# A change to a kernel

A Trainium2 kernel in Tile for eight cores. Each change is traced through the code before it is run; then its result is given, and at the end why.

## The inputs

From the reference program:

~~~python
kernel_name = 'mk_macaron_d1_jaxref_r8_432e40'
_drawn_inputs = setup_float32
def setup_float32(seed: int=0):
    np.random.seed(seed)
    _w = jnp.asarray
    def _L0_attn_setup():
        import jax, jax.numpy as jnp
        import numpy as np
        B, S = (2, 128)
        HIDDEN = 256
        NUM_K, NUM_V = (16, 32)
        DK, DV = (128, 128)
        KCONV = 4
        EPS = 1e-06
        KEY_DIM = NUM_K * DK
        VAL_DIM = NUM_V * DV
        RATIO = NUM_V // NUM_K
        def _l2norm(x):
            return x * jax.lax.rsqrt(jnp.sum(x * x, axis=-1, keepdims=True) + 1e-06)
        key = jax.random.key(0)
        ks = jax.random.split(key, 8)
        sc = lambda k, shape, s=0.02: jax.random.normal(k, shape, jnp.float32) * s
        return {'hidden_states': jax.random.normal(ks[0], (B, S, HIDDEN), jnp.float32), 'W_qkvz': sc(ks[1], (HIDDEN, 2 * KEY_DIM + 2 * VAL_DIM)), 'W_ba': sc(ks[2], (HIDDEN, 2 * NUM_V)), 'conv_weight': sc(ks[3], (2 * KEY_DIM + VAL_DIM, KCONV), 0.1), 'A_log': jnp.log(jax.random.uniform(ks[4], (NUM_V,), jnp.float32, 0.001, 16.0)), 'dt_bias': jnp.ones((NUM_V,), jnp.float32), 'norm_weight': jnp.ones((DV,), jnp.float32), 'W_out': sc(ks[5], (VAL_DIM, HIDDEN))}
    _L0_attn_in = _L0_attn_setup()
    def _L0_ffn_setup():
        import jax, jax.numpy as jnp
        import numpy as np
        E = 8
        TOP_K = 2
        D = 256
        M = 896
        B, S = (2, 256)
        key = jax.random.key(0)
        kx, kg, k1, k2, k3 = jax.random.split(key, 5)
        x = jax.random.normal(kx, (B, S, D), dtype=jnp.float32)
        gate_w = jax.random.normal(kg, (D, E), dtype=jnp.float32) / np.sqrt(D)
        w1 = jax.random.normal(k1, (E, D, M), dtype=jnp.float32) / np.sqrt(D)
        w2 = jax.random.normal(k2, (E, M, D), dtype=jnp.float32) / np.sqrt(M)
        w3 = jax.random.normal(k3, (E, D, M), dtype=jnp.float32) / np.sqrt(D)
        return {'x': x, 'gate_w': gate_w, 'w1': w1, 'w2': w2, 'w3': w3}
    _L0_ffn_in = _L0_ffn_setup()
    _d = {'L0_attn_hidden_states': _L0_attn_in['hidden_states'], 'L0_attn_W_qkvz': _L0_attn_in['W_qkvz'], 'L0_attn_W_ba': _L0_attn_in['W_ba'], 'L0_attn_conv_weight': _L0_attn_in['conv_weight'], 'L0_attn_A_log': _L0_attn_in['A_log'], 'L0_attn_dt_bias': _L0_attn_in['dt_bias'], 'L0_attn_norm_weight': _L0_attn_in['norm_weight'], 'L0_attn_W_out': _L0_attn_in['W_out'], 'L0_ffn_gate_w': _L0_ffn_in['gate_w'], 'L0_ffn_w1': _L0_ffn_in['w1'], 'L0_ffn_w2': _L0_ffn_in['w2'], 'L0_ffn_w3': _L0_ffn_in['w3']}
    _x0 = _d['L0_attn_hidden_states']
    _d['L0_attn_hidden_states'] = jax.random.normal(jax.random.fold_in(jax.random.key(0), 1), (8, 256, 256), dtype=_x0.dtype)
    del _x0
    return _d
def setup_float32(seed=0):
    import zlib
    import numpy as np
    out = dict(_drawn_inputs(seed))
    spreads = {'L0_attn_dt_bias': (1.0, 0.6), 'L0_attn_norm_weight': (1.0, 0.6)}
    factors = {'L0_attn_W_ba': 8.0, 'L0_attn_A_log': 4.494}
    for name, (base, spread) in spreads.items():
        noise = np.random.default_rng([zlib.crc32(name.encode()), seed]).standard_normal(out[name].shape)
        drawn = base * np.exp(spread * noise) if base else spread * noise
        out[name] = jnp.asarray(drawn.astype(out[name].dtype))
    for name, factor in factors.items():
        out[name] = (out[name] * factor).astype(out[name].dtype)
    return out
def setup_inputs():
    return {k: jnp.asarray(v).astype(jnp.bfloat16) for k, v in setup_float32(0).items()}
~~~

## The kernel

This version passes the check below.

~~~python
import numpy as np
import ml_dtypes
import concourse.bass as bass
import concourse.tile as tile
from concourse import mybir
F = mybir.dt.float32
B = mybir.dt.bfloat16
U32 = mybir.dt.uint32
I32 = mybir.dt.int32
OP = mybir.AluOpType
AF = mybir.ActivationFunctionType
AX = mybir.AxisListType
CAP = 96
NE = 8
NRES = 2
NEG = -30000.0
def input_shard_spec():
    return {"L0_attn_hidden_states": (("core_a", "core_b", "hbm"), None, None)}
def _consts():
    p = np.arange(128)[:, None]
    f = np.arange(128)[None, :]
    ident = (p == f)
    tri_i = (p <= f)
    tri_s = (p < f)
    ones = np.ones((128, 128))
    negm = np.where(f < p, NEG, 0.0)
    m1 = -((p // 16) == 2 * (f[:, :64] // 16) + 1).astype(np.float32)
    m2 = -((p // 32) == 2 * (f[:, :64] // 32) + 1).astype(np.float32)
    eye16 = np.tile(np.eye(16).reshape(1, 256), (128, 1))
    blob = np.concatenate([ident, tri_s, tri_i, ones, negm, m1, m2, eye16, -1.0 * (p >= 64), (p % 32) == f[:, :32]], axis=1)
    return blob.astype(ml_dtypes.bfloat16)
def kernel(tc: tile.TileContext, ins: dict, outs: list) -> None:
    nc = tc.nc
    PE, V, S, G, SY = nc.tensor, nc.vector, nc.scalar, nc.gpsimd, nc.sync
    hid = ins["L0_attn_hidden_states"]
    wq, wba, cwt = ins["L0_attn_W_qkvz"], ins["L0_attn_W_ba"], ins["L0_attn_conv_weight"]
    alog, dtb, nw, wo = ins["L0_attn_A_log"], ins["L0_attn_dt_bias"], ins["L0_attn_norm_weight"], ins["L0_attn_W_out"]
    gw, w1, w2, w3 = ins["L0_ffn_gate_w"], ins["L0_ffn_w1"], ins["L0_ffn_w2"], ins["L0_ffn_w3"]
    out = outs[0]
    ctab = nc.inline_tensor(_consts())
    itab = nc.inline_tensor(np.tile(np.concatenate([np.arange(CAP) - 512.0, np.arange(8)])[None, :], (128, 1)).astype(np.float32))
    with tc.sbuf_pool(name="const", bufs=1) as cp, tc.sbuf_pool(name="wts", bufs=1) as wp:
        x0b = cp.tile([128, 2, 256], B, name="x0b")
        SY.dma_start(out=x0b[:], in_=hid[0].rearrange("(b p) d -> p b d", p=128))
        cst = cp.tile([128, 1057], B, name="cst")
        SY.dma_start(out=cst[:], in_=ctab[:])
        gwt = cp.tile([128, 2, 8], B, name="gwt")
        SY.dma_start(out=gwt[:], in_=gw[:, :].rearrange("(k p) e -> p k e", p=128))
        iot = cp.tile([128, CAP + 8], F, name="iot")
        SY.dma_start(out=iot[:], in_=itab[:])
        ident, tri_s, tri_i, ones, negm = (cst[:, 128 * i:128 * i + 128] for i in range(5))
        lm1, lm2, eye16, ind = cst[:, 640:704], cst[:, 704:768], cst[:, 768:1024], cst[0:96, 1025:1057]
        iota = iot[:, 0:CAP]
        iota8 = iot[:, CAP:CAP + 8]
        cwr = cp.tile([64, 512], B, name="cwr")
        SY.dma_start(out=cwr[:], in_=cwt[:, :].rearrange("(b p) j -> b (p j)", p=128))
        def load_expert(pool, e, eng):
            a = pool.tile([128, 2, 896], B, name=f"w1_{e}")
            eng.dma_start(out=a[:], in_=w1[e].rearrange("(k p) m -> p k m", p=128))
            c = pool.tile([128, 2, 896], B, name=f"w3_{e}")
            eng.dma_start(out=c[:], in_=w3[e].rearrange("(k p) m -> p k m", p=128))
            b = pool.tile([128, 7, 256], B, name=f"w2_{e}")
            eng.dma_start(out=b[:], in_=w2[e].rearrange("(k p) d -> p k d", p=128))
            return a, b, c
        resident = [load_expert(wp, e, SY) for e in range(NRES)]
        wbat = cp.tile([128, 2, 64], B, name="wbat")
        alb = cp.tile([128, 32], B, name="alb")
        dtt = cp.tile([128, 32], B, name="dtt")
        nwb = cp.tile([128, 1], B, name="nwb")
        def load_small():
            SY.dma_start(out=wbat[:], in_=wba[:, :].rearrange("(k p) e -> p k e", p=128))
            SY.dma_start(out=alb[:], in_=alog[:].rearrange("(o n) -> o n", o=1).to_broadcast([128, 32]))
            SY.dma_start(out=dtt[:], in_=dtb[:].rearrange("(o n) -> o n", o=1).to_broadcast([128, 32]))
            SY.dma_start(out=nwb[:], in_=nw[:].rearrange("(p o) -> p o", o=1))
        xa = cp.tile([128, 2, 256], F, name="xa")
        xb = cp.tile([128, 2, 256], F, name="xb")
        xc = cp.tile([128, 2, 256], B, name="xc")
        def rsqrt(dst, src, tmp):
            V.tensor_scalar(dst.bitcast(I32), src.bitcast(I32), -0.5, 1597463007.0, OP.mult, OP.add)
            for _ in range(2):
                V.tensor_tensor(tmp, dst, dst, OP.mult)
                V.scalar_tensor_tensor(tmp, tmp, -0.5, src, OP.mult, OP.mult)
                V.scalar_tensor_tensor(dst, tmp, 1.5, dst, OP.add, OP.mult)
        def layernorm(x, pool, psp, tag, bufs=1, tpool=None):
            st = pool.tile([128, 2, 6], F, name="ln_st", tag="ln_st")
            mv = pool.tile([128, 2, 2], F, name="ln_mv", tag="ln_mv")
            rs = pool.tile([128, 2, 1], F, name="ln_rs", tag="ln_rs")
            xn = (tpool or pool).tile([128, 2, 256], F, name="ln_xn", tag="oz" if tpool else "ln_xn")
            hi = (tpool or pool).tile([128, 2, 256], B, name="ln_hi", tag="ozT" if tpool else "ln_hi")
            lo = (tpool or pool).tile([128, 2, 256], B, name="ln_lo", tag="ozT" if tpool else "ln_lo")
            for b in range(2):
                V.bn_stats(st[:, b], x[:, b])
                V.bn_aggr(mv[:, b], st[:, b])
            vv = pool.tile([128, 2, 1], F, name="ln_vv", tag="ln_vv")
            V.tensor_scalar(vv[:], mv[:, :, 1:2], 1e-5, None, OP.add)
            tm = pool.tile([128, 2, 1], F, name="ln_tm", tag="ln_tm")
            rsqrt(rs[:], vv[:], tm[:])
            for b in range(2):
                V.tensor_scalar(xn[:, b], x[:, b], mv[:, b, 0:1], rs[:, b], OP.subtract, OP.mult)
            V.tensor_copy(hi[:], xn[:])
            V.tensor_tensor(lo[:], xn[:], hi[:], OP.subtract)
            xT = pool.tile([128, 2, 2, 256], B, name="ln_xT", tag="ln_xT")
            for s, src in ((0, hi), (1, lo)):
                tp = psp.tile([128, 2, 256], B, name="ln_tp", tag=tag, bufs=bufs)
                for k in range(2):
                    for b in range(2):
                        PE.transpose(tp[:, k, 128 * b:128 * b + 128], src[:, b, 128 * k:128 * k + 128], ident)
                if s == 0:
                    V.tensor_copy(xT[:, s], tp[:])
                else:
                    S.activation(xT[:, s], tp[:], AF.Copy)
            return hi, xT
        def moe(x, xout, extra):
            with tc.sbuf_pool(name="ffn", bufs=1, reuse_waits="tile") as fp, tc.sbuf_pool(name="ffh", bufs=2, reuse_waits="tile") as hp, \
                    tc.psum_pool(name="fps", bufs=1, reuse_waits="tile") as psp:
                wts = resident + extra
                w1t, w2t, w3t = ([w[i] for w in wts] for i in range(3))
                hi, xT = layernorm(x, fp, psp, "misc")
                lg_ps = psp.tile([128, 2, 8], F, name="lg_ps", tag="misc")
                for b in range(2):
                    for i, (s, k) in enumerate([(0, 0), (0, 1), (1, 0), (1, 1)]):
                        PE.matmul(lg_ps[:, b], lhsT=xT[:, s, k, 128 * b:128 * b + 128], rhs=gwt[:, k], start=(i == 0), stop=(i == 3))
                lg = fp.tile([128, 2, 8], F, name="lg")
                V.tensor_copy(lg[:], lg_ps[:])
                mx = fp.tile([128, 2, 8], F, name="mx")
                ix = fp.tile([128, 2, 8], U32, name="ix")
                for b in range(2):
                    V.max(mx[:, b], lg[:, b])
                    V.max_index(ix[:, b], mx[:, b], lg[:, b])
                ixf = fp.tile([128, 2, 2], F, name="ixf")
                V.tensor_copy(ixf[:], ix[:, :, 0:2])
                df = fp.tile([128, 2, 1], F, name="df")
                V.tensor_tensor(df[:], mx[:, :, 0:1], mx[:, :, 1:2], OP.subtract)
                th = fp.tile([128, 2, 1], F, name="th")
                S.activation(th[:], df[:], AF.Tanh, scale=0.5)
                wgt = fp.tile([128, 2, 2], F, name="wgt")
                V.tensor_scalar(wgt[:, :, 0:1], th[:], 0.25, 0.25, OP.mult, OP.add)
                V.tensor_scalar(wgt[:, :, 1:2], th[:], -0.25, 0.25, OP.mult, OP.add)
                m1 = fp.tile([128, 2, 8], F, name="m1")
                m2 = fp.tile([128, 2, 8], F, name="m2")
                msk = fp.tile([128, 2, 8], B, name="msk")
                i8 = iota8[:, None, :].to_broadcast([128, 2, 8])
                V.tensor_tensor(m1[:], i8, ixf[:, :, 0:1].to_broadcast([128, 2, 8]), OP.is_equal)
                V.tensor_tensor(m2[:], i8, ixf[:, :, 1:2].to_broadcast([128, 2, 8]), OP.is_equal)
                V.tensor_tensor(msk[:], m1[:], m2[:], OP.add)
                ps_pos = psp.tile([128, 2, 8], F, name="ps_pos", tag="misc")
                PE.matmul(ps_pos[:, 0], lhsT=tri_s, rhs=msk[:, 0], start=True, stop=True)
                PE.matmul(ps_pos[:, 1], lhsT=ones, rhs=msk[:, 0], start=True, stop=False)
                PE.matmul(ps_pos[:, 1], lhsT=tri_s, rhs=msk[:, 1], start=False, stop=True)
                pos = fp.tile([128, 2, 8], F, name="pos")
                V.scalar_tensor_tensor(pos[:], msk[:], -512.0, ps_pos[:], OP.mult, OP.add)
                Pm = fp.tile([128, 2, 8, CAP], B, name="Pm")
                for b in range(2):
                    V.tensor_tensor(Pm[:, b], iota[:, None, :].to_broadcast([128, 8, CAP]),
                                    pos[:, b, :, None].to_broadcast([128, 8, CAP]), OP.is_equal)
                G.tensor_tensor(m1[:], m1[:], wgt[:, :, 0:1].to_broadcast([128, 2, 8]), OP.mult)
                G.tensor_tensor(m2[:], m2[:], wgt[:, :, 1:2].to_broadcast([128, 2, 8]), OP.mult)
                wt = fp.tile([128, 2, 8], B, name="wt")
                G.tensor_tensor(wt[:], m1[:], m2[:], OP.add)
                Pw = fp.tile([128, 2, 8, CAP], B, name="Pw")
                for b in range(2):
                    G.tensor_tensor(Pw[:, b], Pm[:, b], wt[:, b, :, None].to_broadcast([128, 8, CAP]), OP.mult)
                xg = fp.tile([128, 2, 8 * CAP], B, name="xg")
                HW = 4 * CAP
                for hcol in range(2):
                    for k in range(2):
                        gp = psp.tile([128, HW], F, name="gp", tag="h", bufs=4)
                        for b in range(2):
                            PE.matmul(gp[:], lhsT=hi[:, b, 128 * k:128 * k + 128],
                                      rhs=Pm[:, b, 4 * hcol:4 * hcol + 4].rearrange("p e c -> p (e c)"), start=(b == 0), stop=(b == 1))
                        if k == 0:
                            V.tensor_copy(xg[:, k, HW * hcol:HW * hcol + HW], gp[:])
                        else:
                            S.activation(xg[:, k, HW * hcol:HW * hcol + HW], gp[:], AF.Copy)
                PwT = fp.tile([CAP, 8, 256], B, name="PwT")
                ye = fp.tile([CAP, 8, 256], B, name="ye")
                for e in range(NE):
                    sl = slice(CAP * e, CAP * e + CAP)
                    hT = hp.tile([128, 7, CAP], B, name="hT", tag="hT")
                    sg = hp.tile([128, 7, CAP], B, name="sg", tag="sg")
                    for m0, mn in ((0, 4), (4, 3)):
                        p1 = psp.tile([128, 4, CAP], F, name="p1", tag="h", bufs=4)
                        p3 = psp.tile([128, 4, CAP], F, name="p3", tag="h", bufs=4)
                        for m in range(mn):
                            for k in range(2):
                                PE.matmul(p1[:, m], lhsT=w1t[e][:, k, 128 * (m0 + m):128 * (m0 + m) + 128], rhs=xg[:, k, sl], start=(k == 0), stop=(k == 1))
                        for m in range(mn):
                            for k in range(2):
                                PE.matmul(p3[:, m], lhsT=w3t[e][:, k, 128 * (m0 + m):128 * (m0 + m) + 128], rhs=xg[:, k, sl], start=(k == 0), stop=(k == 1))
                        S.activation(sg[:, m0:m0 + mn], p1[:, 0:mn], AF.Silu)
                        V.tensor_tensor(hT[:, m0:m0 + mn], p3[:, 0:mn], sg[:, m0:m0 + mn], OP.mult)
                    tpw = psp.tile([CAP, 256], B, name="tpw", tag="misc")
                    for b in range(2):
                        PE.transpose(tpw[:, 128 * b:128 * b + 128], Pw[:, b, e], ident)
                    V.tensor_copy(PwT[:, e], tpw[:])
                    yp = psp.tile([CAP, 256], F, name="yp", tag="y", bufs=1)
                    for m in range(7):
                        PE.matmul(yp[:], lhsT=hT[:, m], rhs=w2t[e][:, m], start=(m == 0), stop=(m == 6))
                    S.activation(ye[:, e], yp[:], AF.Copy)
                for b in range(2):
                    cb = psp.tile([128, 256], F, name="cb", tag=f"cb{b}")
                    for e in range(NE):
                        PE.matmul(cb[:], lhsT=PwT[:, e, 128 * b:128 * b + 128], rhs=ye[:, e], start=(e == 0), stop=(e == NE - 1))
                    V.tensor_tensor(xout[:, b], cb[:], x[:, b], OP.add)
        with tc.psum_pool(name="cps", bufs=1, reuse_waits="tile") as cps:
            cwp = cps.tile([128, 4, 64], B, name="cwp")
            for j in range(4):
                PE.transpose(cwp[:, j], cwr[:].rearrange("b (p j) -> b j p", j=4)[:, j], ident[0:64, 0:64])
            cw = cp.tile([128, 4, 64], F, name="cw")
            V.tensor_copy(cw[:], cwp[:])
        with tc.sbuf_pool(name="wx1", bufs=1, side="right") as wx:
            extra = [load_expert(wx, e, SY) for e in range(NRES, NE)]
            load_small()
            moe(x0b, xa, extra)
        with tc.sbuf_pool(name="ap", bufs=1, reuse_waits="tile") as ap, tc.sbuf_pool(name="a2", bufs=2, reuse_waits="tile") as a2, \
                tc.psum_pool(name="aps", bufs=1, reuse_waits="tile") as psp, \
                tc.tile_pool(name="scr", bufs=2, space=bass.MemoryType.DRAM) as dpool, \
                tc.tile_pool(name="zscr", bufs=1, space=bass.MemoryType.DRAM) as zpool:
            upg = tc.sbuf_pool(name="up", bufs=1, side="right", reuse_waits="tile")
            up = upg.__enter__()
            hi, xT = layernorm(xa, ap, psp, "m", 6, a2)
            Dm = up.tile([128, 16, 2, 2, 128], B, name="Dm")
            nwf = ap.tile([128, 1], F, name="nwf")
            V.tensor_copy(nwf[:], nwb[:])
            n4 = negm[:, None, :].to_broadcast([128, 4, 128])
            def decay(h):
                dp = psp.tile([128, 4, 128], F, name="dp", tag="n", bufs=2)
                for u in range(4):
                    v, c = u // 2, u % 2
                    hd = ind[:, 2 * h + v:2 * h + v + 1].to_broadcast([96, 128])
                    PE.matmul(dp[:, u], lhsT=hd, rhs=GT[:, 0, c], start=True, stop=False)
                    PE.matmul(dp[:, u], lhsT=GT[:, 1, c], rhs=hd, start=False, stop=True)
                dc = up.tile([128, 4, 128], F, name="dc", tag="dc", bufs=2)
                V.tensor_scalar(dc[:], dp[:], 0.0, None, OP.min)
                S.activation(Dm[:, h].rearrange("p v c i -> p (v c) i"), dc[:], AF.Exp)
            NY = 4
            ybuf = [up.tile([128, 4, 260], B, name=f"ysb{i}") for i in range(NY)]
            for i in range(NY):
                G.memset(ybuf[i][:, :, 0:3], 0.0)
            WS = 16512
            def diag(t):
                return t[:].rearrange("w (b x) -> (w b) x", x=2064)[:, 0:2048].rearrange("l (r c) -> l r c", c=128)[:, :, 0:16]
            ztile = a2.tile([128, 16, 128], B, name="X", tag="X", bufs=2)
            G.memset(ztile[:], 0.0)
            zscr = []
            for i in range(2):
                zscr.append([zpool.tile([16, WS], B, name=f"zscr{i}{x}") for x in range(2)])
                for x in range(2):
                    SY.dma_start(out=zscr[i][x][:, 0:16384].rearrange("w (p i) -> p w i", i=128), in_=ztile[:])
            Gs = []
            for i in range(2):
                g1 = ap.tile([128, 2, 4, 4, 2, 16], B, name=f"G1_{i}")
                g2 = ap.tile([128, 2, 4, 2, 2, 32], B, name=f"G2_{i}")
                g3 = ap.tile([128, 2, 4, 64], B, name=f"G3_{i}")
                G.memset(g1[:], 0.0)
                G.memset(g2[:], 0.0)
                Gs.append((g1, g2, g3))
            nm3 = ap.tile([128, 1], F, name="nm3")
            V.tensor_copy(nm3[:], cst[:, 1024:1025])
            def proj(h, which, eng):
                if which == 0:
                    Wh = up.tile([128, 2, 512], B, name="Wh", tag="Wh", bufs=3)
                    SY.dma_start(out=Wh[:], in_=wq[:, 768 * h:768 * h + 512].rearrange("(k p) m -> p k m", p=128))
                    proj.W[h] = Wh
                Wh = proj.W[h]
                y = ybuf[h % NY]
                yp = psp.tile([128, 2, 256], F, name="yp", tag="m", bufs=6)
                for j in range(2):
                    i = 2 * which + j
                    for k in range(2):
                        PE.matmul(yp[:, j], lhsT=Wh[:, k, 128 * i:128 * i + 128], rhs=xT[:, 0, k], start=(k == 0), stop=(k == 1))
                dst = y[:, 2 * which:2 * which + 2, 3:259]
                if eng == "v":
                    V.tensor_copy(dst, yp[:])
                else:
                    S.activation(dst, yp[:], AF.Copy)
            proj.W = {}
            for h in range(3):
                proj(h, 0, 'v')
                proj(h, 1, 's')
            ba = psp.tile([128, 2, 64], F, name="ba", tag="m", bufs=6)
            for c in range(2):
                for i, (s, k) in enumerate([(0, 0), (0, 1), (1, 0), (1, 1)]):
                    PE.matmul(ba[:, c], lhsT=xT[:, s, k, 128 * c:128 * c + 128], rhs=wbat[:, k], start=(i == 0), stop=(i == 3))
            z = ap.tile([128, 2, 2, 32], F, name="gz")
            ba4 = ba[:].rearrange("p c (h r) -> p c h r", r=4)
            for c in range(2):
                V.tensor_tensor(z[:, 0, c].rearrange("p (h r) -> p h r", r=2), ba4[:, c, :, 2:4],
                                dtt[:].rearrange("p (h r) -> p h r", r=2), OP.add)
                V.tensor_scalar(z[:, 1, c].rearrange("p (h r) -> p h r", r=2), ba4[:, c, :, 0:2], -1.0, None, OP.mult)
            az = ap.tile([128, 2, 2, 32], F, name="az")
            V.scalar_tensor_tensor(az[:], z[:], -1.0, z[:], OP.mult, OP.max)
            S.activation(az[:], az[:], AF.Exp, scale=-1.0)
            S.activation(az[:], az[:], AF.Ln, bias=1.0)
            sp = ap.tile([128, 2, 2, 32], F, name="sp")
            V.scalar_tensor_tensor(sp[:], z[:], 0.0, az[:], OP.max, OP.add)
            ea = ap.tile([128, 32], F, name="ea")
            S.activation(ea[:], alb[:], AF.Exp)
            gg = ap.tile([128, 2, 32], F, name="gg")
            V.tensor_tensor(gg[:], sp[:, 0], ea[:, None, :].to_broadcast([128, 2, 32]), OP.mult)
            V.tensor_scalar(gg[:], gg[:], -1.0, -88.0, OP.mult, OP.max)
            gs = ap.tile([128, 2, 2, 32], B, name="gs")
            V.tensor_copy(gs[:, 0], gg[:])
            V.tensor_tensor(gs[:, 1], gg[:], gs[:, 0], OP.subtract)
            gc = psp.tile([128, 2, 32], F, name="gc", tag="m", bufs=6)
            for s in range(2):
                PE.matmul(gc[:], lhsT=tri_i, rhs=gs[:, s], start=(s == 0), stop=(s == 1))
            GB = ap.tile([128, 2, 2, 32], F, name="GB")
            V.tensor_copy(GB[:, 0], gc[:])
            V.scalar_tensor_tensor(GB[:, 1], gc[:], -1.0, sp[:, 1], OP.mult, OP.subtract)
            GS = ap.tile([128, 2, 2, 3, 32], B, name="GS")
            V.tensor_copy(GS[:, :, :, 0], GB[:])
            V.tensor_tensor(GB[:], GB[:], GS[:, :, :, 0], OP.subtract)
            V.tensor_copy(GS[:, :, :, 1], GB[:])
            V.tensor_tensor(GS[:, :, :, 2], GB[:], GS[:, :, :, 1], OP.subtract)
            gt = psp.tile([96, 2, 2, 128], B, name="gt", tag="n", bufs=2)
            for k in range(2):
                for c in range(2):
                    PE.transpose(gt[:, k, c], GS[:, k, c].rearrange("p s h -> p (s h)"), ident)
            GT = ap.tile([96, 2, 2, 128], B, name="GT")
            V.tensor_copy(GT[:], gt[:])
            eG = ap.tile([128, 32], F, name="eG")
            S.activation(eG[:], gc[:, 1], AF.Exp)
            nG = ap.tile([128, 32], F, name="nG")
            V.tensor_scalar(nG[:], eG[:], -1.0, None, OP.mult)
            def hip(f):
                with tc.high_priority():
                    f()
            class Pair:
                pass
            def pair_steps(p):
                o = Pair()
                og, pq = groups[p // 2], p % 2
                tA = (0, 2, 4.5, 7, 8.5, 10.5)
                nb = 2 * T + 23 + p * TC - p * T
                H = (2 * p, 2 * p + 1)
                st = []
                def pre():
                    o.dg = []
                    for q, h in enumerate(H):
                        dg = up.tile([128, 4, 4, 128], B, name="dg", tag="dg", bufs=4)
                        for i, bk in enumerate([h, 16 + h, 32 + 2 * h, 33 + 2 * h]):
                            G.affine_select(out=dg[:, i], in_=cw[:, :, bk:bk + 1].to_broadcast([128, 4, 128]), pattern=[[0, 4], [1, 128]],
                                            compare_op=OP.is_equal, fill=0.0, base=0, channel_multiplier=-1)
                        o.dg.append(dg)
                st.append((-T, pre))
                if p >= (NY + 1) // 2:
                    for q, h in enumerate(H):
                        st.append((0 + q, lambda h=h: proj(h, 0, "s")))
                        st.append((0.5 + q, lambda h=h: proj(h, 1, "v")))
                def convqk():
                    o.kq = [a2.tile([128, 2, 2, 128], B, name=f"kq{c}", tag=f"kq{c}", bufs=(2, 6)[c]) for c in range(2)]
                    o.sq = up.tile([128, 2, 2, 2, 128], B, name="sq", tag="sq", bufs=1)
                    for q, h in enumerate(H):
                        y = ybuf[h % NY]
                        qp = psp.tile([128, 2, 256], F, name="qp", tag="m", bufs=6)
                        for i in range(2):
                            for t in range(4):
                                PE.matmul(qp[:, 1 - i], lhsT=o.dg[q][:, i, t], rhs=y[:, i, t:t + 256], start=(t == 0), stop=(t == 3))
                        for c in range(2):
                            S.activation(o.kq[c][:, q], qp[:].rearrange("p k (c t) -> p k c t", c=2)[:, :, c], AF.Silu)
                            V.tensor_tensor(o.sq[:, q, c], o.kq[c][:, q], o.kq[c][:, q], OP.mult)
                st.append((tA[1], convqk))
                def convv():
                    o.vt = a2.tile([128, 2, 2, 256], B, name="vt", tag="vt", bufs=6)
                    for q, h in enumerate(H):
                        y = ybuf[h % NY]
                        vp = psp.tile([128, 2, 2, 128], F, name="vp", tag="m", bufs=6)
                        for c in range(2):
                            for v in range(2):
                                for t in range(4):
                                    PE.matmul(vp[:, c, v], lhsT=y[:, 2 + v, 128 * c + t:128 * c + t + 128], rhs=o.dg[q][:, 2 + v, t], start=(t == 0), stop=(t == 3))
                        S.activation(o.vt[:, q], vp[:].rearrange("p c v d -> p c (v d)"), AF.Silu)
                st.append((tA[2], convv))
                def zproj():
                    o.zs = a2.tile([128, 2, 2, 256], B, name="zs", tag="zs", bufs=2)
                    for q in range(2):
                        zp = psp.tile([128, 2, 256], F, name="zp", tag="m", bufs=6)
                        for c in range(2):
                            for k in range(2):
                                PE.matmul(zp[:, c], lhsT=xT[:, 0, k, 128 * c:128 * c + 128], rhs=o.Wz[:, q, k], start=(k == 0), stop=(k == 1))
                        S.activation(o.zs[:, q], zp[:], AF.Silu)
                st.append((nb + 3, zproj))
                def ldz():
                    o.Wz = a2.tile([128, 2, 2, 256], B, name="Wz", tag="Wz", bufs=2)
                    for q, h in enumerate(H):
                        SY.dma_start(out=o.Wz[:, q], in_=wq[:, 768 * h + 512:768 * h + 768].rearrange("(k p) m -> p k m", p=128))
                st.append((nb - 10, ldz))
                def norms():
                    np_ = psp.tile([128, 2, 2, 2], F, name="np", tag="m", bufs=6)
                    for q in range(2):
                        for c in range(2):
                            for i in range(2):
                                PE.matmul(np_[:, q, c, i:i + 1], lhsT=o.sq[:, q, c, i], rhs=ones[:, 0:1], start=True, stop=True)
                    o.ss = a2.tile([128, 2, 2, 2], F, name="ss", tag="ss", bufs=7)
                    V.tensor_scalar(o.ss[:], np_[:], 1e-6, None, OP.add)
                    o.ik2 = a2.tile([128, 2, 2, 1], F, name="ik2", tag="ik2")
                    V.reciprocal(o.ik2[:], o.ss[:, :, :, 0:1])
                    nk = a2.tile([128, 2, 2, 1], F, name="nk", tag="nk")
                    tm = a2.tile([128, 2, 2, 1], F, name="tm", tag="tm")
                    rsqrt(nk[:], o.ss[:, :, :, 0:1], tm[:])
                    V.tensor_tensor(nk[:], nk[:], o.ss[:, :, :, 0:1], OP.mult)
                    for q in range(2):
                        for c in range(2):
                            V.tensor_scalar(o.vt[:, q, c], o.vt[:, q, c], nk[:, q, c], None, OP.mult)
                st.append((tA[3], norms))
                def kkqk():
                    o.U = a2.tile([128, 2, 4, 128], B, name="U", tag="U", bufs=6)
                    o.P = a2.tile([128, 2, 4, 128], B, name="P", tag="P", bufs=6)
                    o.kt = a2.tile([128, 2, 128], B, name="kt", tag="kt", bufs=6)
                    o.dl = a2.tile([128, 2, 2, 1], F, name="dl", tag="dl", bufs=6)
                    km = up.tile([128, 2, 2, 2, 128], B, name="km", tag="km", bufs=1)
                    for q, h in enumerate(H):
                        sp2 = psp.tile([128, 2, 2, 128], F, name="sp2", tag="m", bufs=6)
                        for c in range(2):
                            PE.matmul(sp2[:, c].rearrange("p a b -> p (a b)"), lhsT=o.kq[c][:, q, 0], rhs=o.kq[c][:, q].rearrange("p a b -> p (a b)"), start=True, stop=True)
                        for c in range(2):
                            S.activation(km[:, q, c].rearrange("p a b -> p (a b)"), sp2[:, c].rearrange("p a b -> p (a b)"), AF.Copy, scale=o.ik2[:, q, c])
                        for v in range(2):
                            V.tensor_tensor(o.U[:, q, 2 * v:2 * v + 2], km[:, q, :, 0], Dm[:, h, v], OP.mult)
                            G.tensor_tensor(o.P[:, q, 2 * v:2 * v + 2], km[:, q, :, 1], Dm[:, h, v], OP.mult)
                        G.affine_select(out=o.P[:, q], in_=o.P[:, q], pattern=[[0, 4], [1, 128]], compare_op=OP.is_ge, fill=0.0, base=0, channel_multiplier=-1)
                        G.tensor_copy(o.dl[:, q], Dm[:, h, :, 0, 127:128])
                    kp = psp.tile([128, 2, 128], B, name="kp", tag="m", bufs=6)
                    for q in range(2):
                        PE.transpose(kp[:, q], o.kq[0][:, q, 0], ident)
                    for q in range(2):
                        S.activation(o.kt[:, q], kp[:, q], AF.Copy, scale=o.ik2[:, q, 0])
                st.append((tA[5], kkqk))
                def dump():
                    if pq == 0:
                        og.scr = dpool.tile([16, WS], B, name="scr", tag="scr")
                    SY.dma_start(out=og.scr[8 * pq:8 * pq + 8, 0:16384].rearrange("w (p i) -> p w i", i=128),
                                 in_=o.U[:].rearrange("p q u i -> p (q u) i"))
                st.append((tA[5] + 0.2, lambda: hip(dump)))
                def l1(q):
                    g1 = Gs[p % 2][0]
                    w0 = 8 * pq + 4 * q
                    Xh = og.X[:, w0:w0 + 4].rearrange("p u (a x c) -> p u a x c", x=2, c=16)
                    Zh = og.Z[:, w0:w0 + 4].rearrange("p u (a x c) -> p u a x c", x=2, c=16)
                    gp = psp.tile([128, 4, 4, 16], F, name="gp", tag="n", bufs=2)
                    for u in range(4):
                        PE.matmul(gp[:, u], lhsT=o.U[:, q, u], rhs=Xh[:, u, :, 0, :], start=True, stop=True)
                    V.tensor_tensor(g1[:, q, :, :, 0, :], gp[:], lm1.rearrange("p (a c) -> p a c", c=16)[:, None].to_broadcast([128, 4, 4, 16]), OP.mult)
                def l1b(q):
                    g1 = Gs[p % 2][0]
                    w0 = 8 * pq + 4 * q
                    Xh = og.X[:, w0:w0 + 4].rearrange("p u (a x c) -> p u a x c", x=2, c=16)
                    Zh = og.Z[:, w0:w0 + 4].rearrange("p u (a x c) -> p u a x c", x=2, c=16)
                    xp = psp.tile([128, 4, 3, 16], F, name="xp", tag="n", bufs=2)
                    for u in range(4):
                        PE.matmul(xp[:, u], lhsT=og.Z[:, w0 + u], rhs=g1[:, q, u, 0:3, 0, :], start=True, stop=True)
                    zp = psp.tile([128, 4, 4, 16], F, name="zpn", tag="n", bufs=2)
                    for u in range(4):
                        PE.matmul(zp[:, u], lhsT=ident, rhs=Zh[:, u, :, 1, :], start=True, stop=False)
                        PE.matmul(zp[:, u], lhsT=g1[:, q, u].rearrange("p a x c -> p (a x c)"), rhs=Zh[:, u, :, 1, :], start=False, stop=True)
                    V.tensor_tensor(Xh[:, :, 0:3, 0, :], xp[:], Xh[:, :, 0:3, 0, :], OP.add)
                    S.activation(Zh[:, :, :, 1, :], zp[:], AF.Copy)
                def l2(q):
                    g2 = Gs[p % 2][1]
                    w0 = 8 * pq + 4 * q
                    Xh = og.X[:, w0:w0 + 4].rearrange("p u (a x c) -> p u a x c", x=2, c=32)
                    gp = psp.tile([128, 4, 2, 32], F, name="gp", tag="n", bufs=2)
                    for u in range(4):
                        PE.matmul(gp[:, u], lhsT=o.U[:, q, u], rhs=Xh[:, u, :, 0, :], start=True, stop=True)
                    V.tensor_tensor(g2[:, q, :, :, 0, :], gp[:], lm2.rearrange("p (a c) -> p a c", c=32)[:, None].to_broadcast([128, 4, 2, 32]), OP.mult)
                def l2b(q):
                    g2 = Gs[p % 2][1]
                    w0 = 8 * pq + 4 * q
                    Xh = og.X[:, w0:w0 + 4].rearrange("p u (a x c) -> p u a x c", x=2, c=32)
                    Zh = og.Z[:, w0:w0 + 4].rearrange("p u (a x c) -> p u a x c", x=2, c=32)
                    xp = psp.tile([128, 4, 32], F, name="xp", tag="n", bufs=2)
                    for u in range(4):
                        PE.matmul(xp[:, u], lhsT=og.Z[:, w0 + u], rhs=g2[:, q, u, 0, 0, :], start=True, stop=True)
                    zp = psp.tile([128, 4, 2, 32], F, name="zpn", tag="n", bufs=2)
                    for u in range(4):
                        PE.matmul(zp[:, u], lhsT=ident, rhs=Zh[:, u, :, 1, :], start=True, stop=False)
                        PE.matmul(zp[:, u], lhsT=g2[:, q, u].rearrange("p a x c -> p (a x c)"), rhs=Zh[:, u, :, 1, :], start=False, stop=True)
                    V.tensor_tensor(Xh[:, :, 0, 0, :], xp[:], Xh[:, :, 0, 0, :], OP.add)
                    S.activation(Zh[:, :, :, 1, :], zp[:], AF.Copy)
                def l3(q):
                    g3 = Gs[p % 2][2]
                    w0 = 8 * pq + 4 * q
                    gp = psp.tile([128, 4, 64], F, name="gp", tag="n", bufs=2)
                    for u in range(4):
                        PE.matmul(gp[:, u], lhsT=o.U[:, q, u], rhs=og.X[:, w0 + u, 0:64], start=True, stop=True)
                    S.activation(g3[:, q], gp[:], AF.Copy, scale=nm3[:])
                def l3b(q):
                    g3 = Gs[p % 2][2]
                    w0 = 8 * pq + 4 * q
                    zp = psp.tile([128, 4, 64], F, name="zpn", tag="n", bufs=2)
                    for u in range(4):
                        PE.matmul(zp[0:64, u], lhsT=g3[:, q, u], rhs=og.Z[:, w0 + u, 64:128], start=True, stop=True)
                    S.activation(og.Z[0:64, w0:w0 + 4, 64:128], zp[0:64], AF.Copy)
                for i, f in enumerate((l1, l1b, l2, l2b, l3, l3b)):
                    for q in range(2):
                        st.append((nb + 1.2 * i + 0.6 * q, lambda f=f, q=q: f(q)))
                def c0():
                    o.Y = a2.tile([128, 2, 2, 256], B, name="Y", tag="Y", bufs=2)
                    o.wY = a2.tile([128, 2, 2, 128], B, name="wY", tag="wY", bufs=2)
                    for q, h in enumerate(H):
                        yp0 = psp.tile([128, 2, 128], F, name="yp0", tag="m", bufs=6)
                        for v in range(2):
                            PE.matmul(yp0[:, v], lhsT=og.Z[:, 8 * pq + 4 * q + 2 * v], rhs=o.vt[:, q, 0, 128 * v:128 * v + 128], start=True, stop=True)
                        S.activation(o.Y[:, q, 0], yp0[:].rearrange("p v d -> p (v d)"), AF.Copy)
                        for v in range(2):
                            V.tensor_scalar(o.wY[:, q, v], o.Y[:, q, 0, 128 * v:128 * v + 128], o.dl[:, q, v], None, OP.mult)
                st.append((nb + 7.5 + 0, c0))
                def c1():
                    o.St = a2.tile([128, 2, 256], B, name="St", tag="St", bufs=2)
                    for q in range(2):
                        s1p = psp.tile([128, 256], F, name="s1p", tag="m", bufs=6)
                        PE.matmul(s1p[:], lhsT=o.kt[:, q], rhs=o.wY[:, q].rearrange("p v d -> p (v d)"), start=True, stop=True)
                        S.activation(o.St[:, q], s1p[:], AF.Copy)
                st.append((nb + 7.5 + 2, c1))
                def c2():
                    o.R1 = a2.tile([128, 2, 2, 128], B, name="R1", tag="R1", bufs=2)
                    o.qS = a2.tile([128, 2, 2, 128], B, name="qS", tag="qS", bufs=2)
                    for q, h in enumerate(H):
                        ks = psp.tile([128, 2, 2, 128], F, name="ks", tag="m", bufs=6)
                        for i in range(2):
                            PE.matmul(ks[:, i].rearrange("p v d -> p (v d)"), lhsT=o.kq[1][:, q, i], rhs=o.St[:, q], start=True, stop=True)
                        for v in range(2):
                            V.scalar_tensor_tensor(o.R1[:, q, v], ks[:, 0, v], nG[:, 2 * h + v:2 * h + v + 1], o.vt[:, q, 1, 128 * v:128 * v + 128], OP.mult, OP.add)
                            S.activation(o.qS[:, q, v], ks[:, 1, v], AF.Copy, scale=eG[:, 2 * h + v:2 * h + v + 1])
                st.append((nb + 7.5 + 4, c2))
                def c3():
                    for q in range(2):
                        yp1 = psp.tile([128, 2, 128], F, name="yp1", tag="m", bufs=6)
                        for v in range(2):
                            PE.matmul(yp1[:, v], lhsT=og.Z[:, 8 * pq + 4 * q + 2 * v + 1], rhs=o.R1[:, q, v], start=True, stop=True)
                        S.activation(o.Y[:, q, 1], yp1[:].rearrange("p v d -> p (v d)"), AF.Copy)
                st.append((nb + 7.5 + 6, c3))
                def c4():
                    o.sm = a2.tile([128, 2, 2, 2], F, name="sm", tag="sm")
                    o.op = []
                    for q in range(2):
                        op = psp.tile([128, 2, 2, 128], F, name="op", tag="m", bufs=6)
                        for v in range(2):
                            PE.matmul(op[:, 0, v], lhsT=o.P[:, q, 2 * v], rhs=o.Y[:, q, 0, 128 * v:128 * v + 128], start=True, stop=True)
                        for v in range(2):
                            PE.matmul(op[:, 1, v], lhsT=ident, rhs=o.qS[:, q, v], start=True, stop=False)
                            PE.matmul(op[:, 1, v], lhsT=o.P[:, q, 2 * v + 1], rhs=o.Y[:, q, 1, 128 * v:128 * v + 128], start=False, stop=True)
                        junk = a2.tile([128, 128], B, name="junk", tag="junk")
                        for c in range(2):
                            for v in range(2):
                                S.activation(junk[:], op[:, c, v], AF.Square, accum_out=o.sm[:, q, c, v:v + 1])
                        o.op.append(op)
                st.append((nb + 7.5 + 8, c4))
                def c5():
                    sqe = a2.tile([128, 2, 2, 1], F, name="sqe", tag="sqe")
                    V.tensor_scalar(sqe[:], o.ss[:, :, :, 1:2], 128.0 * 1e-6, None, OP.mult)
                    sme = a2.tile([128, 2, 2, 2], F, name="sme", tag="sme")
                    for q in range(2):
                        V.scalar_tensor_tensor(sme[:, q], o.sm[:, q], 1.0 / 128.0, sqe[:, q].to_broadcast([128, 2, 2]), OP.mult, OP.add)
                    rst = a2.tile([128, 2, 2, 2], F, name="rst", tag="rst")
                    tm2 = a2.tile([128, 2, 2, 2], F, name="tm2", tag="tm2")
                    rsqrt(rst[:], sme[:], tm2[:])
                    o.oz = a2.tile([128, 2, 2, 2, 128], B, name="oz", tag="oz", bufs=2)
                    for q in range(2):
                        for c in range(2):
                            for v in range(2):
                                V.scalar_tensor_tensor(o.oz[:, q, v, c], o.op[q][:, c, v], rst[:, q, c, v:v + 1], o.zs[:, q, c, 128 * v:128 * v + 128], OP.mult, OP.mult)
                st.append((nb + 7.5 + 10.5, c5))
                def c6():
                    o.wo = a2.tile([128, 4, 256], B, name="wot", tag="wot", bufs=2)
                    SY.dma_start(out=o.wo[:], in_=wo[512 * p:512 * p + 512, :].rearrange("(h p) d -> p h d", p=128))
                st.append((nb - 8, c6))
                def c7():
                    o.ozT = a2.tile([128, 2, 2, 2, 128], B, name="ozT", tag="ozT", bufs=2)
                    for q in range(2):
                        tz = psp.tile([128, 4, 128], B, name="tz", tag="m", bufs=6)
                        for v in range(2):
                            for c in range(2):
                                PE.transpose(tz[:, 2 * v + c], o.oz[:, q, v, c], ident)
                        S.activation(o.ozT[:, q].rearrange("p a b d -> p (a b) d"), tz[:], AF.Copy, scale=nwf[:])
                st.append((nb + 7.5 + 13, c7))
                def c8():
                    ac = psp.tile([128, 2, 256], F, name="ac", tag="m", bufs=6)
                    for c in range(2):
                        for u in range(4):
                            PE.matmul(ac[:, c], lhsT=o.ozT[:, u // 2, u % 2, c], rhs=o.wo[:, u], start=(u == 0), stop=(u == 3))
                    V.tensor_tensor(xb[:], ac[:], (xa if p == 0 else xb)[:], OP.add)
                st.append((nb + 7.5 + 15, c8))
                return [(p * T + t, f) for t, f in st]
            def group_steps(g):
                og = groups[g]
                base = (2 * g + 1) * T + 18
                st = []
                def ld():
                    og.Li = a2.tile([128, 256], B, name="Li", tag="Li", bufs=1)
                    SY.dma_start(out=og.Li[:].rearrange("p (r c) -> p r c", c=16), in_=diag(og.scr))
                st.append((base - 7, ld))
                def init():
                    og.nL = a2.tile([128, 16, 16], B, name="nL", tag="nL", bufs=1)
                    og.XZ = a2.tile([128, 2, 16, 16], B, name="XZ", tag="XZ", bufs=1)
                    V.tensor_scalar(og.nL[:].rearrange("p i j -> p j i"), og.Li[:].rearrange("p (j i) -> p j i", i=16), -1.0, None, OP.mult)
                    V.tensor_copy(og.XZ[:, 1].rearrange("p a b -> p (a b)"), eye16)
                st.append((base, init))
                def blk8(t):
                    return bass.AP(t.tensor, t.offset, [t.ap[0], [136, 2], [16, 8], [1, 8]])
                def sub(i):
                    tm = a2.tile([128, 2, 8, 8], B, name="tms", tag="tms", bufs=2)
                    nl8, z8 = blk8(og.nL[:]), blk8(og.XZ[:, 1])
                    V.tensor_tensor(tm[:, :, 0:i, 0:i], nl8[:, :, i:i + 1, 0:i].to_broadcast([128, 2, i, i]), z8[:, :, 0:i, 0:i], OP.mult)
                    with nc.allow_low_precision("bf16 inverse entries"):
                        V.tensor_reduce(z8[:, :, 0:i, i], tm[:, :, 0:i, 0:i], AX.X, OP.add)
                for i in range(1, 8):
                    st.append((base + 0.45 * i, lambda i=i: sub(i)))
                def sub2():
                    Zt = og.XZ[:, 1]
                    tm = a2.tile([128, 8, 8, 8], B, name="tm8", tag="tm8", bufs=2)
                    V.tensor_tensor(tm[:], og.nL[:, 8:16, None, 0:8].to_broadcast([128, 8, 8, 8]), Zt[:, None, 0:8, 0:8].to_broadcast([128, 8, 8, 8]), OP.mult)
                    T8 = a2.tile([128, 8, 8], B, name="T8", tag="T8", bufs=1)
                    with nc.allow_low_precision("bf16 inverse entries"):
                        V.tensor_reduce(T8[:].rearrange("p c k -> p k c"), tm[:], AX.X, OP.add)
                    tm = a2.tile([128, 8, 8, 8], B, name="tm8", tag="tm8", bufs=2)
                    V.tensor_tensor(tm[:], T8[:, :, :, None].to_broadcast([128, 8, 8, 8]), Zt[:, None, 8:16, 8:16].to_broadcast([128, 8, 8, 8]), OP.mult)
                    with nc.allow_low_precision("bf16 inverse entries"):
                        V.tensor_reduce(Zt[:, 0:8, 8:16], tm[:].rearrange("p c k i -> p c i k"), AX.X, OP.add)
                st.append((base + 4, sub2))
                def fin():
                    V.tensor_copy(og.XZ[:, 0].rearrange("p j c -> p c j"), og.XZ[:, 1])
                    for x, nm, zs_ in ((1, "Z", zscr[g % 2][1]), (0, "X", zscr[g % 2][0])):
                        SY.dma_start(out=diag(zs_), in_=og.XZ[:, x])
                        t = a2.tile([128, 16, 128], B, name=nm, tag=nm, bufs=2)
                        SY.dma_start(out=t[:], in_=zs_[:, 0:16384].rearrange("w (p i) -> p w i", i=128))
                        setattr(og, nm, t)
                st.append((base + 6, fin))
                def hi_(f):
                    def g_():
                        with tc.high_priority():
                            f()
                    return g_
                return [(t, hi_(f)) for t, f in st]
            T = 11.0
            TC = 12.0
            RELOAD = 40
            groups = [Pair() for _ in range(4)]
            plan = []
            for h in range(16):
                plan.append((-40 + h, lambda h=h: decay(h)))
                if 3 <= h < NY:
                    plan.append((-40 + 2 * (h - 3) + 0.2, lambda h=h: proj(h, 0, "v")))
                    plan.append((-40 + 2 * (h - 3) + 0.7, lambda h=h: proj(h, 1, "v")))
            for p in range(8):
                plan += pair_steps(p)
            for g in range(4):
                plan += group_steps(g)
            plan.sort(key=lambda t: t[0])
            tail = 7 * T + 12
            wx = None
            hot = False
            late = 7 * T + RELOAD
            for t, f in plan:
                if t > -20 and not hot:
                    hot = True
                    tc.no_sync_barrier()
                if t > tail and upg is not None:
                    upg.__exit__(None, None, None)
                    upg = None
                if t > late and wx is None:
                    wxg = tc.sbuf_pool(name="wx2", bufs=1, side="right", reuse_waits="tile")
                    wx = wxg.__enter__()
                    extra = [load_expert(wx, e, S) for e in range(NRES, NE - 1)]
                f()
        with tc.sbuf_pool(name="wx3", bufs=1, reuse_waits="tile") as wx:
            moe(xb, xc, extra + [load_expert(wx, NE - 1, S)])
        wxg.__exit__(None, None, None)
        with tc.sbuf_pool(name="gat", bufs=1) as gp:
            every = gp.tile([128, 8, 2, 256], B, name="every")
            with tc.collective(replica_groups=[list(range(8))], shared_outs=[every[:]], sems=1) as cc:
                (recv,) = cc.sems
                cc.remote_dma_broadcast_einops(every[:].rearrange("p r b d -> p r (b d)"), xc[:].rearrange("p b d -> p (b d)"), remote_sem=recv, repeat="R p f -> S p R f")
                cc.wait_inc(recv, 16, acquire=[every[:]])
            for b in range(2):
                [SY, S][b].dma_start(out=out[:, 128 * b:128 * b + 128, :].rearrange("r p d -> p r d"), in_=every[:, :, b])
~~~

## The check

Each version is built for the chip and then run in the instruction-level simulator with its race detector on. The run must end, and the outputs must be finite and agree with the reference within bounds. A version can fail by a data race, a semaphore race, a deadlock, NaN or inf, wrong values, a read of memory that it has not written, or a refusal by the build. The simulator fills memory that was never written with NaN and refuses most reads of bytes that still belong to an earlier tile. Tile gives a tile its slot at its first write; tiles of one tag take their slots in the order in which the code first writes them, while other ready work may be reordered; a deadlock over slots is found when the kernel is built.

## Change 1, to the kernel above

~~~diff
--- before.py
+++ after.py
@@ -332,7 +332,7 @@
                 o = Pair()
                 og, pq = groups[p // 2], p % 2
                 tA = (0, 2, 4.5, 7, 8.5, 10.5)
-                nb = 2 * T + 23 + p * TC - p * T
+                nb = S0 + p * TC - p * T
                 H = (2 * p, 2 * p + 1)
                 st = []
                 def pre():
@@ -621,10 +621,11 @@
                 st.append((base + 4, sub2))
                 def fin():
                     V.tensor_copy(og.XZ[:, 0].rearrange("p j c -> p c j"), og.XZ[:, 1])
-                    for x, nm, zs_ in ((1, "Z", zscr[g % 2][1]), (0, "X", zscr[g % 2][0])):
-                        SY.dma_start(out=diag(zs_), in_=og.XZ[:, x])
+                    for x in range(2):
+                        SY.dma_start(out=diag(zscr[g % 2][x]), in_=og.XZ[:, x])
+                    for x, nm in enumerate(("X", "Z")):
                         t = a2.tile([128, 16, 128], B, name=nm, tag=nm, bufs=2)
-                        SY.dma_start(out=t[:], in_=zs_[:, 0:16384].rearrange("w (p i) -> p w i", i=128))
+                        SY.dma_start(out=t[:], in_=zscr[g % 2][x][:, 0:16384].rearrange("w (p i) -> p w i", i=128))
                         setattr(og, nm, t)
                 st.append((base + 6, fin))
                 def hi_(f):
@@ -633,8 +634,10 @@
                             f()
                     return g_
                 return [(t, hi_(f)) for t, f in st]
-            T = 11.0
+            T = 10.0
             TC = 12.0
+            S0 = 50.0
+            BARS = (0, 2, 4, 6)
             RELOAD = 40
             groups = [Pair() for _ in range(4)]
             plan = []
@@ -647,6 +650,8 @@
                 plan += pair_steps(p)
             for g in range(4):
                 plan += group_steps(g)
+            for p in BARS:
+                plan.append((S0 + p * TC - 0.01, tc.no_sync_barrier))
             plan.sort(key=lambda t: t[0])
             tail = 7 * T + 12
             wx = None
~~~

### Trace

1. The diff, hunk by hunk.
 - `nb = S0 + p * TC - p * T`: absolute start of the solve and scan steps of pair p moves from 45 + 12p to 50 + 12p.
 - `fin`: the two scatter DMAs into `zscr[g % 2][x]` are issued first, then the two reloads, X before Z. Tags "X" and "Z" of `a2`, bufs=2, unchanged.
 - `T` 11 to 10, and new `S0 = 50.0` and `BARS = (0, 2, 4, 6)`. T also moves `base`, `tail` and `late`.
 - Four `tc.no_sync_barrier` entries in the plan at 49.99, 73.99, 97.99 and 121.99.

2. Names. `S0` is read inside `pair_steps`, which is called after `S0` is set, as with `T` and `TC`. `tc.no_sync_barrier` is called with no argument, as the passing `tc.no_sync_barrier()` is. The sort uses key `t[0]` only, so callables are never compared. This closes.

3. `fin` reordering. Does a reload read `zscr` before its scatter? Each reload reads `zscr[g % 2][x][:, 0:16384]`, and `SY.dma_start(out=diag(zscr[g % 2][x]), in_=og.XZ[:, x])` precedes it in the code on the same tile. Two DMAs on one queue are not ordered by that queue, as the Trainium skill's DMA page says, but Tile records the read-after-write on the DRAM tile and emits the semaphore. `XZ[:, 0]` still holds X and index 1 holds Z, so names match. No fault here.

4. New absolute times.
 - convqk: 10p + 2. convv: 10p + 4.5. norms: 10p + 7. kkqk: 10p + 10.5. dump: 10p + 10.7.
 - l1 to l3b: 50 + 12p to 56.6 + 12p. c0: 57.5 + 12p. c2: 61.5 + 12p. c3: 63.5 + 12p. c4: 65.5 + 12p. c5: 68 + 12p. c8: 72.5 + 12p.
 - Groups: base = 28, 48, 68, 88; ld 21, 41, 61, 81; fin 34, 54, 74, 94.

5. Producers before consumers. dump of pair 1 is at 20.7 and ld(0) at 21; dump(7) is at 80.7 and ld(3) at 81. fin(0) = 34 precedes l1(0) = 50; fin(1) = 54 precedes 74; fin(2) = 74 precedes 98; fin(3) = 94 precedes 122. norms(7) = 77 precedes c0(7). Every read follows its writer in the code.

6. Do six-deep tags still cover the lag?
 - `vt`: pair 7 is written at 74.5 and pair 1 last read by c2 at 73.5.
 - `P`: pair 7 at 80.5, pair 1 last read by c4 at 77.5.
 - `U`, `kt`, `dl`: read earlier than `P`.
 - `ss`, seven deep: pair 7 at 77, c5(0) at 68.
 - `kq1`: pair 6 at 62, c2(0) at 61.5. Pair 7 at 72, but c2(1) at 73.5, so the write now stands before the last read of the tile whose slot it needs.

7. Is such an inversion itself a deadlock? The passing kernel has one: `wot`, bufs=2, c6(p+2) at 61 + 12p and c8(p) at 67.5 + 12p. The write waits for its slot while other ready work runs ahead, so an inversion alone is tolerated. For `kq1`, the blocked ACT writes of convqk(7) are not needed by c2(1), whose `St` comes from c1(1) at 71.5. Both stand before 73.99, so no barrier separates them.

8. The barriers change what may run ahead: work after a barrier may not be scheduled ahead of work before it. So for each inversion the question is whether a barrier falls between the waiting write and the read that frees its slot.
 - `wot`: c6(p+2) is at 66 + 12p, c8(p) at 72.5 + 12p: (66, 72.5), (78, 84.5), (90, 96.5), (102, 108.5), (114, 120.5), (126, 132.5). None contains 73.99, 97.99 or 121.99.
 - `kq1`: (72, 73.5), none.

9. Tag "X". First writes in order: `ztile`, X0, X1, X2, X3 over two slots. X2 at 74 needs X0, last read by l3 of pair 1 at 62 + 4.8 + 0.6 = 67.4. X3 at 94 needs X1, last read by l3 of pair 3 at 91.4. In order, so X closes.

10. Tag "Z", bufs=2. Z is read later than X: c0 and c3 take `lhsT=og.Z[:, 8 * pq + 4 * q + 2 * v + 1]`.
 - Z2 at 74 needs the slot of Z0, last read by c3(1) at 50 + 12 + 13.5 = 75.5. Inverted, but 73.99 lies before both, so Z2's DMA can wait while c3(1) runs.
 - Z3 at 94 needs the slot of Z1, last read by c3(3) at 50 + 36 + 13.5 = 99.5. The barrier at 97.99 lies between.
 - Old times for comparison: fin(2) = 79 against c3(1) = 70.5, and fin(3) = 101 against c3(3) = 94.5. Both were in order, so the change creates both inversions.

11. Following Z3. The reload `SY.dma_start(out=t[:], ...)` of fin(3) is the first write of Z3, so it needs a slot there. Z2 holds one slot until c3(5) at 123.5; Z1 holds the other until c3(3). c3(3) stands after the barrier at 97.99, which must wait for the reload at 94. The reload waits for the release of Z1, which waits for c3(3). That is a cycle. `hip`-style high priority on `fin` cannot free a slot. `no_sync_barrier`'s body is left out; if it constrained only same-engine pairs, SY and PE would not be tied and the cycle would open. Its name and its use as the boundary before the hot phase fit a barrier over all traced work.

12. Remaining places. `up` is closed at the first step past 82, after kkqk(7) = 80.5, the last reader of `Dm`. `wx2` opens past 110, after that exit, as before. `wY`, `Y`, `St`, `zs` and `Wz` keep their relative times, since all moved by the same 5. `og.scr` at g+2 is written 40 units later than at g. PSUM tags `m` and `n` keep their widths, and c4 to c5 still holds two `op` tiles. `zscr[0]` is rewritten at 74 after fin(0)'s reload at 34, and Tile orders that. No operand shape or engine changes.

13. Weighing. The cycle of Z3, barrier and c3(3) does not depend on timing: it follows from the code order, and it is met while the slots are assigned at build time. Nothing else found gives a race or wrong values. The forecast is a deadlock over the slots of tag "Z", reported by the build; the doubt left is the exact reach of the barrier.

Verdict before the run: it deadlocks (chance of passing: 17 in 100).

### Result

The version deadlocked.

~~~text
concourse.bass_interp.DeadlockException: Deadlock detected!
Tile Z_3404 (needed by I-3405, InstDMACopy from kernel.py::628) is waiting for a slot of tag 'Z' (without tag= or offset=, a tile's tag is its name) of pool 'a2' (bufs=2); all of that tag's slots are held by Z_2135, Z_2825.
If the tiles on a line above must be live at the same time, raise bufs= for their tag or give some of them another tag.
Core 0, ins I-3452, InstTileBarrier from kernel.py::671 deadlocked waiting for instruction I-3405, InstDMACopy from kernel.py::628 to start in instruction I-3452
Core 0, ins I-3454, InstMatmult from kernel.py::443 deadlocked waiting for instruction I-3452, InstTileBarrier from kernel.py::671 to start in instruction I-3454
Core 0, ins I-3455, InstMatmult from kernel.py::443 deadlocked waiting for instruction I-3454, InstMatmult from kernel.py::443 to start in instruction I-3455
Core 0, ins I-3455, InstMatmult from kernel.py::443 deadlocked waiting for instruction I-3452, InstTileBarrier from kernel.py::671 to start in instruction I-3455
Core 0, ins I-3456, InstMatmult from kernel.py::443 deadlocked waiting for instruction I-3455, InstMatmult from kernel.py::443 to start in instruction I-3456
Core 0, ins I-3457, InstMatmult from kernel.py::443 deadlocked waiting for instruction I-3456, InstMatmult from 
~~~

## Trying a fix

Steps 10 and 11 found this: `Z_3404` is Z3, its holders `Z_2135` and `Z_2825` are Z1 and Z2, and `I-3452` is likely the 97.99 barrier. The message is cut. Z3's first write must follow `c3(3)`; moving `fin` supplies that without more SBUF.

~~~diff
--- before.py
+++ after.py
@@ -628,5 +628,5 @@
                         SY.dma_start(out=t[:], in_=zscr[g % 2][x][:, 0:16384].rearrange("w (p i) -> p w i", i=128))
                         setattr(og, nm, t)
-                st.append((base + 6, fin))
+                st.append((max(base + 6, S0 + (2 * g - 3) * TC + 13.6), fin))
                 def hi_(f):
                     def g_():
~~~

`fin` of groups 0 to 3 now stands at 34, 54, 75.6 and 99.6, so Z2 follows `c3(1)` at 75.5 and Z3 follows `c3(3)` at 99.5. Readers start at 98 and 122, still later. `XZ` has one slot, but `init` of group 3 stands at 88, after 75.6. No space is added. The remaining doubt is the inversion of `kq1` at 72 against 73.5, which no barrier separates, or a fault that the deadlock hid. Chance of passing: 86 in 100.

The patched version passed the check.

The run confirms that the deadlock is gone and that the `kq1` inversion is harmless here; the patched version was not run on a chip. The patch cures the fault for the check. It gives up starting both scatters and the X reload of group 3 before the barrier at 97.99, though only the Z reload was blocked. No run tested the move of group 2 alone. "Z3's first write must follow `c3(3)`" is stricter than the rule: with two slots and that barrier kept, the write has only to stand after the barrier, since a write between 97.99 and 99.5 would have no barrier before the read that frees its slot; no run tested that place. The barrier's time was marked likely; the plan bears it out, since 97.99 is the only barrier between 94 and 99.5.

## Why change 1 failed

The deciding rule is that work traced after `tc.no_sync_barrier` waits for the barrier, and the barrier waits for what was traced before it. The message shows both waits. Before the change the reload of group 3 stood at 101, after the `c3` read at 94.5, and no barrier was planned among these steps. An early write without a barrier in the gap can wait while the read runs, as that of `wot` does in the passing kernel.

On a chip. The build stops while the instructions are being ordered, so no program exists and nothing reaches a chip.

The trace in hindsight. One detail of step 10 is false: the quoted operand with `2 * v + 1` is that of `c3` alone, while `c0` takes `og.Z[:, 8 * pq + 4 * q + 2 * v]`. Both read `Z` and `c3` is the later, so the times stand. Steps 10 and 11 decided it, and the recount of their times agrees.

Steps 8 and 11 rested on the reach of `no_sync_barrier`, whose body is left out. The message settles that doubt: an `InstDMACopy` blocks the barrier and the barrier blocks an `InstMatmult`, so different engines are tied.

The `kq1` inversion of step 6 (72 against 73.5) is untouched by the repair, and the patched version passed, as step 7 expected.

To carry over. When scheduling barriers are added or step times move in a Tile kernel, list for each bounded tag the first write that reuses a slot and the last read that frees it. No barrier may fall after that write and before that read.
